# A change to a kernel

A Trainium2 kernel in Tile. Each change is traced through the code before it is run; then its result is given, and at the end why.

## The inputs

From the reference program:

~~~python
kernel_name = 'mk_cond_resid_d4_seqx_r4_9d0153'
~~~

The reference program's inputs, by name, type and shape:

~~~text
x: float32 [32, 64, 1024]
itok_B_78_3631: int32 [32]
itok_B_0_15: int32 [32]
itok_B_1_14: int32 [32]
itok_B_2_6: int32 [32]
L0_cond_log_dt: float32 [64]
L0_cond_C: float32 [64, 64, 2]
L0_cond_log_A_real: float32 [64, 64]
L0_cond_A_imag: float32 [64, 64]
L0_cond_D: float32 [64]
L1_cond_weight: float32 [16, 1024, 1024]
L2_cond_weight: float32 [16, 1024, 1024]
L3_cond_W_gate: float32 [2752, 1024]
L3_cond_W_up: float32 [2752, 1024]
L3_cond_W_down: float32 [1024, 2752]
L3_cond_A_gate: float32 [1, 16, 16, 1024]
L3_cond_B_gate: float32 [1, 16, 2752, 16]
L3_cond_A_up: float32 [1, 16, 16, 1024]
L3_cond_B_up: float32 [1, 16, 2752, 16]
L3_cond_A_down: float32 [1, 16, 16, 2752]
L3_cond_B_down: float32 [1, 16, 1024, 16]
~~~

## The kernel

This version passes the check below. Parts that the changes do not touch are left out, as marked.

~~~python
# ... lines 1 to 4 stand in the diff
from concourse import mybir
from concourse._compat import with_exitstack
F32 = mybir.dt.float32
I32 = mybir.dt.int32
AF = mybir.ActivationFunctionType
# ... lines 10 to 15 stand in the diff
NS = 64
KT = L // P
NCK = 4
BC = B // NCK
TC = BC * H
F = 2752
FM = F // (2 * P)
FH = FM * P
REST = P // 2
BLOCKS = ((0, 2), (2, 6), (6, FM))
MB = 4
MG = 2
NG = FM // MG
EARLY = 16
# ... lines 30 to 36 stand in the diff
QP = KQ * P
# ... lines 38 to 45 stand in the diff
KROW = P + L
TWO_PI = 2.0 * math.pi
MAGIC = 1.5 * 2.0**23
C1 = 6.28125
C2 = float(int((TWO_PI - C1) * 2.0**20) / 2.0**20)
# ... lines 51 to 54 left out
CO_LVAL = 0
# ... lines 56 to 64 left out
def kernel_body(
# ... lines 66 to 73 left out
    ids_lora: bass.AP,
    w1: bass.AP,
    w2: bass.AP,
    wg: bass.AP,
    wu: bass.AP,
    wd: bass.AP,
    ag: bass.AP,
    au: bass.AP,
    ad: bass.AP,
    bgu: bass.AP,
# ... lines 84 to 89 stand in the diff
    nc = tc.nc
    cpool = ctx.enter_context(tc.tile_pool(name="cpool", bufs=1))
    xpool = ctx.enter_context(tc.tile_pool(name="xpool", bufs=2))
    wpool = ctx.enter_context(tc.tile_pool(name="wpool", bufs=ROTATING))
    psum = ctx.enter_context(
        tc.tile_pool(name="psum", bufs=8, space=bass.MemoryType.PSUM)
    )
    dpool = ctx.enter_context(
        tc.tile_pool(name="dpool", bufs=1, space=bass.MemoryType.DRAM)
    )
    def ps_tile(name):
        return psum.tile([P, 512], F32, tag="ps", name=name)
# ... lines 102 to 104 left out
        return xpool.tile([P, KT, TC], F32, tag="x", name=f"x{c}")
    ctx.enter_context(tc.manual_schedule(engines={PE}))
    place = x_tile("_early")
    xs = [x_tile(0)]
# ... lines 109 to 137 left out
        wt = early.pop(0) if own else wpool.tile([P, L], F32, tag="w", name=name)
        w = (w1, w2)[layer]
        load = nc.sync.dma_start(wt, w[bass.ds(e, 1), kt].rearrange("e p f -> p (e f)"))
        return wt, load.ins
    own = {3 * i + 2 for i in range(len(early))}
    held = {}
    def first_weights():
        rotating = [k for k in range(3 * len(early)) if k not in own][:ROTATING]
        last, at_ = [], None
        for k in sorted([*own, *rotating]):
            layer, b = list(layers(0))[k // KT]
            if at_ != k // KT:
                at_, e = k // KT, adapter_id(layer, b, last)
# ... lines 151 to 153 left out
    def weights():
        k = 0
        for layer, b in (at_ for c in range(NCK) for at_ in layers(c)):
            e = None
            for kt in range(KT):
                if k in held:
                    yield held.pop(k)
                else:
                    if e is None:
                        e = adapter_id(layer, b, loads)
                        loads.append(None)
                    wt, loads[-1] = load_weight(e, layer, b, kt, False)
                    yield wt
                k += 1
    stream = weights()
    before = first_weights()
    def fetch(ha):
        for _ in range(FIRST_LOADS if ha == 0 else 1):
            next(before, None)
    convolution(tc, cst, consts, xt, xf, ssm, lens, xs[0], cd, ps_tile, fetch)
# ... lines 174 to 180 stand in the diff
            with tc.issue_after(done_first[0]):
                nc.sync.dma_start(xs[c], xt[:, c])
        n = H // HA // 4
        for q in quarters:
            t = wpool.tile([P, n * HA, KT * BC], F32, tag="w", name=f"cv{c}_{q}")
            with tc.issue_after(done_first[0]):
                nc.sync.dma_start(
                    t.rearrange("p i k -> p (i k)"),
                    cd[c - 1, :, q * n : (q + 1) * n].rearrange("p g e -> p (g e)"),
# ... lines 190 to 200 stand in the diff
    nc.vector.tensor_scalar(
        rowf, il, float(R), cst[:, CO_R : CO_R + 1], ALU.mult, ALU.add
    )
    rows_half = cpool.tile([P, NCK, 2], I32, tag="rowh", name="rows_half")
    nc.vector.tensor_copy(rows_half.rearrange("p c t -> p (c t)"), rowf[:, NCK:])
    rows = cpool.tile([P, NCK, FM + 1], I32, tag="rows", name="rows")
    for c in range(NCK):
        nc.vector.tensor_scalar(
            rows[:, c, :],
            cst[:, CO_OFF : CO_OFF + FM + 1],
            rowf[:, c : c + 1],
# ... lines 212 to 218 stand in the diff
        for kt in range(KT):
            wt = next(stream)
            for s in range(2):
                for i in range(4):
                    nc.tensor.matmul(
                        acc[i * S : (i + 1) * S, s * 256 : (s + 1) * 256],
                        xs[c][:, kt, lo + s * S : lo + (s + 1) * S],
                        wt[:, i * 256 : (i + 1) * 256],
                        start=(kt == 0 and s == 0),
# ... lines 228 to 230 left out
        y = ypool.tile([P, 512], F32, tag="y", name=f"y{layer}_{b}")
        nc.vector.transpose(y, acc)
        cols = xs[c][:, :, lo : lo + H].rearrange("p k (s t) -> p k s t", t=S)
        nc.vector.tensor_add(cols, cols, y.rearrange("p (s k t) -> p k s t", s=2, t=S))
    def adapters(c):
        for layer, b in layers(c):
            yield adapter(layer, b)
    for _ in adapters(0):
# ... lines 239 to 244 stand in the diff
        nc.gpsimd.indirect_dma_start(
            out=t,
            out_offset=None,
            in_=table,
            in_offset=bass.IndirectOffsetOnAxis(ap=at_, axis=0),
        )
    def b_rows(c, piece):
        t = gpool.tile([P, 4, P], F32, tag="bgu", name=f"bgu_{c}_{piece}")
        gather(t.rearrange("p g f -> p (g f)"), bgu, rows[:, c, piece : piece + 1])
        return t
    apool = ctx.enter_context(
        tc.tile_pool(name="apool", bufs=MB // MG, side="right", reuse_waits="tile")
    )
    phase = ExitStack()
    ctx.enter_context(phase)
    qpool = [phase.enter_context(
        tc.tile_pool(name="qpool", bufs=1, side="right", reuse_waits="tile")
    )]
# ... lines 263 to 270 stand in the diff
                    after.enter_context(tc.issue_after(cols[-4]))
                e = nc.values_load(
                    ids_sb[0:1, 2 * B + c * BC + b : 2 * B + c * BC + b + 1],
                    engines=[POOL],
                    min_val=0,
                    max_val=NE - 1,
                )
            load = nc.gpsimd.dma_start(
# ... lines 279 to 287 stand in the diff
        tms[name] = hpool.tile([P, 2 * H], F32, tag=f"tm_{name}", name=f"tm_{name}")
    rest1 = hpool.tile([P, TC], F32, tag="rest1", name="rest1")
    rest2 = hpool.tile([P, 2, TH], F32, tag="rest2", name="rest2")
    def pair(j):
        return slice(2 * R * j, 2 * R * (j + 1))
    def low_rank(at, n, x_of, name):
        ps = ps_tile(f"pl_{name}")[:, : 2 * H]
# ... lines 295 to 305 left out
    def low_rank_down(at, acts, name, tv, last):
        v = gpool.tile([P, 2 * H], F32, tag="tv", name=f"tv_{name}", bufs=2)
        ps = low_rank(at, len(acts), lambda i: acts[i], name)
# ... lines 309 to 316 left out
    def expand(bt, name, groups):
        banks = [ps_tile(f"pe{j}_{name}") for j in range(BC // 2)]
        n = max(at_ for _, at_ in groups) + 1
        for g, (table, at_) in enumerate(groups):
            for j, ps in enumerate(banks):
                nc.tensor.matmul(
                    ps[:, at_ * 2 * H : (at_ + 1) * 2 * H],
                    bt[pair(j), g],
                    tms[table][pair(j)],
                    start=(g == 0),
                    stop=True,
# ... lines 328 to 339 stand in the diff
        nc.vector.tensor_sub(s3, a11, a21)
        nc.vector.tensor_sub(s4, a12, s2)
        return a11, a12, s4, a22, s1, s2, s3
    def stationary(w, n, s):
# ... lines 344 to 351 stand in the diff
        nc.vector.tensor_sub(t3, b22, b12)
        nc.vector.tensor_sub(t4, b21, t2)
# ... lines 354 to 376 stand in the diff
                [wts[m][1] for m in range(MG)],
                [sts[m][:, 0:2] for m in range(MG)],
                [sts[m][:, 2:3] for m in range(MG)],
            ][q]
            n = 1 if q == 3 else 2
            t = qpool[0].tile([P, 2, 4, KQ, P], F32, tag="kept", name=f"kept{q}_{name}", bufs=2)
            a11, a12, a21, a22 = (
                src[m][:, :, k * KQ : (k + 1) * KQ, :] for m in range(MG) for k in range(2)
            )
            sides(a11, a12, a21, a22, *(t[:, :n, i] for i in range(4)))
            nc.gpsimd.dma_start(
                sums[2 * gi + g][2 * q : 2 * q + n].rearrange("j p e -> p j e"),
                t[:, :n].rearrange("p j i k f -> p j (i k f)"),
            )
        def kept_parts():
            d = parts[2 * gi + g]
            for lo, n, at_ in ((0, 1, [wts[m][1][:, 0:1] for m in range(MG)]), (1, 3, sts)):
                to = d[lo : lo + n].rearrange("j p e -> p j e")
                nc.gpsimd.dma_start(
                    to[:, :, : 2 * QP], at_[0][:, :n].rearrange("p j k f -> p j (k f)")
                )
                nc.gpsimd.dma_start(
                    to[:, :, 2 * QP :],
                    at_[1][:, :n, KQ:].rearrange("p j k f -> p j (k f)"),
                )
        for m in range(MG):
            ws = sides_of[m]
            def product(ps, j, start):
                for kt in range(KH):
                    nc.tensor.matmul(
                        ps,
                        ws[j][:, kt, :],
                        xb[j][:, kt, :],
                        start=start and kt == 0,
                        stop=kt == KH - 1,
                        skip_group_check=True,
                    )
            pa, pb, pc = (ps_tile(f"pf{i}_{name}_{m}")[:, :TH] for i in range(3))
# ... lines 415 to 464 stand in the diff
                        nc.tensor.matmul(
                            ps[:, to * TQ : (to + 1) * TQ],
                            w[i][:, k, :],
                            xb[:, j, SLOT[i], k, :],
                            start=start and k == 0 and to == 0,
                            stop=k == KQ - 1,
# ... lines 471 to 496 stand in the diff
            ]
        def quarter(t):
            return [
                t[:, i, :, q * TH : (q + 1) * TH].rearrange("p m (q n) -> p m q n", q=2)
                for i in (0, 1)
                for q in (0, 1)
            ]
# ... lines 504 to 581 stand in the diff
            for t in (0, 1)
        ]
        if c == 0:
            xd = qpool[0].tile([P, 7, KH, TH], F32, tag="xd", name=f"xd_{c}")
            for i, q in enumerate((0, 2, 3)):
                nc.scalar.copy(xd[:, 4 + i], xq[q])
            xb = moving(*xq, *(xd[:, i] for i in range(4)))
            return (xd[:, 4], xd[:, 5], xd[:, 6], *xb[3:])
        xd = qpool[0].tile([P, 7, 7, KQ, TQ], F32, tag="xd", name=f"xd_{c}")
        def q_of(k, t):
            q = xq[2 * k + t].rearrange("p (k s) (t n) -> p k t s n", k=2, t=2)
# ... lines 593 to 640 stand in the diff
                wl = gpool.tile([P, 2, 2, L // 2], F32, tag="lt", name=f"wl_{c}", bufs=1)
                for t in (0, 1):
                    wl_t = wl[:, t].rearrange("p i f -> p (i f)")
# ... lines 644 to 694 stand in the diff
                                *term,
                                start=(s0 == m0 and i == 0 and home[j] % 2 == 0),
# ... lines 697 to 735 stand in the diff
        s1 = ctx.enter_context(tc.tile_pool(name="s1", bufs=1))
        s2 = ctx.enter_context(tc.tile_pool(name="s2", bufs=2))
        s3 = ctx.enter_context(tc.tile_pool(name="s3", bufs=3))
        dram = ctx.enter_context(
            tc.tile_pool(name="kdram", bufs=1, space=bass.MemoryType.DRAM)
        )
        par = s1.tile([P, 6, H], F32, tag="par", name="par")
# ... lines 743 to 749 left out
        def small():
            n_small[0] += 1
            return s1.tile([P, H], F32, tag=f"sm{n_small[0]}", name=f"sm{n_small[0]}")
# ... lines 753 to 950 left out
        ready = [kernels(0), kernels(1)]
# ... lines 952 to 983 left out
def _layouts(np, v):
# ... lines 985 to 991 left out
    ssm = np.stack(
# ... lines 993 to 1000 left out
        axis=1,
    )
    def adapters(w):
        w = w.reshape(NE, KT, 4, S, KT, P)
        return w.transpose(0, 4, 5, 2, 1, 3).reshape(NE, KT, P, L)
    def halves(w, axis):
        w = np.moveaxis(w, axis, 0)
        return w[: 2 * FH].reshape(2, FM, P, -1), w[2 * FH :]
    def hidden(w):
        w, left = halves(w, 0)
        w = w.reshape(2, FM, P, KT, P).transpose(0, 1, 4, 3, 2).reshape(2, FM, P, L)
        left = left.reshape(-1, KT, P).transpose(2, 1, 0)
        return w, left[:, :, :P], left[:, :, P:]
    wg, wg1, wg2 = hidden(v["L3_cond_W_gate"])
    wu, wu1, wu2 = hidden(v["L3_cond_W_up"])
    wr = np.stack([wg1, wu1, np.concatenate([wu2, wg2], axis=2)])
    def quarters(w):
        w = w.reshape(2, NG, MG, P, 2, 2, QP)
        w = np.stack([w[0, :, :, :, 0], w[0, :, :, :, 1], w[1, :, :, :, 1]], axis=1)
# ... lines 1020 to 1029 stand in the diff
    a, left = halves(v["L3_cond_A_down"][0].reshape(NE * R, F), 1)
    a = a.reshape(2, FM, P, NE, R).transpose(3, 2, 0, 1, 4)
    ad = np.zeros((NE, len(BLOCKS), P, 2 * MB, R), np.float32)
    for i, (m0, m1) in enumerate(BLOCKS):
        n = 2 * (m1 - m0)
        ad[:, i, :, :n] = a[:, :, :, m0:m1].reshape(NE, P, n, R)
    left = left.reshape(P + REST, NE, R).transpose(1, 0, 2)
    n = 2 * BLOCKS[0][1]
    ad[:, 0, :, n] = left[:, :P]
    ad[:, 0, REST:, n + 1] = left[:, P:]
    def b_rows(b):
        b, left = halves(b[0].transpose(1, 0, 2).reshape(F, NE * R), 0)
        b = b.reshape(2, NG, MG, P, NE * R).transpose(1, 4, 0, 2, 3)
        return b.reshape(NG, NE * R, 2 * MG, P), left.T
    (bg, bg_left), (bu, bu_left) = b_rows(v["L3_cond_B_gate"]), b_rows(v["L3_cond_B_up"])
    bgu = np.zeros((FM + 1, NE * R, 4, P), np.float32)
# ... lines 1046 to 1052 left out
    half = np.repeat(v["itok_B_2_6"].reshape(2 * NCK, BC // 2), R, axis=1).T
    lora = np.concatenate([lora, np.concatenate([half, half])], axis=1)
    arrays = {
# ... lines 1056 to 1062 left out
        "w1": adapters(v["L1_cond_weight"]),
        "w2": adapters(v["L2_cond_weight"]),
        "wg": wg,
        "wu": wu,
        "wd": wd,
        "ag": ag,
        "au": au,
        "ad": ad,
        "bgu": bgu.reshape((FM + 1) * NE * R, 4 * P),
# ... lines 1072 to 1077 stand in the diff
def kernel(**inputs):
    import numpy as np
    import concourse.bacc as bacc
    from concourse.bass_utils import run_bass_kernel_spmd
    arrays = _layouts(np, {k: np.asarray(a) for k, a in inputs.items()})
# ... lines 1083 to 1098 left out
~~~

## The check

Each version is built for the chip and then run in the instruction-level simulator with its race detector on. The run must end, and the outputs must be finite and agree with the reference within bounds. A version can fail by a data race, a semaphore race, a deadlock, NaN or inf, wrong values, a read of memory that it has not written, or a refusal by the build. The simulator fills memory that was never written with NaN and refuses most reads of bytes that still belong to an earlier tile. Tile gives a tile its slot at its first write; tiles of one tag take their slots in the order in which the code first writes them, while other ready work may be reordered; a deadlock over slots is found when the kernel is built. The race detector takes semaphore waits and drains, with what follows from them, as order. Queue order serves between TensorE's matmuls and transposes, except in the row-tile case below; on another engine it does not order a compute instruction's write after an earlier compute instruction's read, whatever the distance. It also counts as data races, when nothing orders them, two engines on one PSUM bank and 32-partition quadrant, reads included; two matmuls from different row tiles of one tiling mode into one bank and quadrant; and two Pool instructions in which different Q7 cores both read or both write the same 16 partitions, the cores being counted from each operand's start partition. A wait on an engine's compute instruction covers its earlier compute instructions. Most reads of SBUF or PSUM bytes last written under another tensor's name are refused, padding included.

## Change 1, to the kernel above

~~~diff
--- before.py
+++ after.py
@@ -1,4 +1,5 @@
 import math
+from collections import deque
 from contextlib import ExitStack
 import concourse.bass as bass
 import concourse.tile as tile
@@ -10,6 +11,8 @@
 ALU = mybir.AluOpType
 PE = mybir.EngineType.PE
 SP = mybir.EngineType.SP
+DVE = mybir.EngineType.DVE
+ACT = mybir.EngineType.Activation
 POOL = mybir.EngineType.Pool
 P = 128
 B, H, L = 32, 64, 1024
@@ -30,7 +33,7 @@
 FIRST_LOADS = 8
 ROTATING = 9
 HA = 4
-SEG = (2, 4, 2)
+SEG = 2
 TH = TC // 2
 KH = KT // 2
 TQ, KQ = TH // 2, KH // 2
@@ -38,8 +41,6 @@
 R = 16
 S = 32
 NE = 16
-NPIECE = 2 * BC
-AT_GATED, AT_DOWN = 3, 5
 GROUPS = (4, 4, 8, 8, 8, 8, 8, 8, 8)
 HG = max(GROUPS)
 LQ = 32
@@ -84,6 +85,7 @@
     bd: bass.AP,
     wq: bass.AP,
     wr: bass.AP,
+    wd_tile: bass.AP,
     wd_rest: bass.AP,
     out: bass.AP,
 ):
@@ -174,7 +176,15 @@
     for _ in before:
         pass
     came = {}
-    last_add = []
+    later = deque()
+    def fill(us):
+        while later and later[0][0] <= us:
+            cost, f = later.popleft()
+            us -= cost
+            f()
+    def flush():
+        while later:
+            later.popleft()[1]()
     def bring(c, quarters):
         if quarters[0] == 0:
             xs.append(x_tile(c))
@@ -190,11 +200,16 @@
                 )
             came[q] = t
     def take(c, quarters):
-        n = H // 4
+        n, half = H // 4, KT * BC // 2
         for q in quarters:
-            xv = xs[c].rearrange("p k (b h) -> p (k b) h", h=H)[:, :, q * n : (q + 1) * n]
-            with tc.issue_after(last_add[-1]):
-                nc.vector.tensor_add(xv, xv, came.pop(q).rearrange("p i k -> p k i"))
+            t = came.pop(q)
+            for i in (0, 1):
+                def add(q=q, t=t, i=i):
+                    rows_ = slice(i * half, (i + 1) * half)
+                    xv = xs[c].rearrange("p k (b h) -> p (k b) h", h=H)
+                    xv = xv[:, rows_, q * n : (q + 1) * n]
+                    nc.vector.tensor_add(xv, xv, t.rearrange("p i k -> p k i")[:, rows_])
+                later.append((1.0, add))
     il = cpool.tile([P, 3 * NCK], I32, tag="il", name="il")
     nc.sync.dma_start(il, ids_lora)
     rowf = cpool.tile([P, 3 * NCK], F32, tag="rowf", name="rowf")
@@ -212,7 +227,7 @@
             None,
             ALU.add,
         )
-    ypool = ctx.enter_context(tc.tile_pool(name="ypool", bufs=2, reuse_waits="tile"))
+    ypool = ctx.enter_context(tc.tile_pool(name="ypool", bufs=1, reuse_waits="tile"))
     def adapter(layer, b):
         c, lo = b // BC, (b % BC) * H
         acc = ps_tile(f"pa{layer}_{b}")
@@ -239,6 +254,7 @@
         pass
     done_first = [loads[-1]]
     first.close()
+    ctx.enter_context(tc.manual_schedule(engines={DVE, ACT}))
     hpool = ctx.enter_context(tc.tile_pool(name="hpool", bufs=1, reuse_waits="tile"))
     gpool = ctx.enter_context(tc.tile_pool(name="gpool", bufs=2, reuse_waits="tile"))
     def gather(t, table, at_):
@@ -263,8 +279,8 @@
     sums = [dpool.tile([7, P, 4 * QP], F32, tag=f"sums{i}", name=f"sums{i}") for i in range(2 * NG)]
     parts = [dpool.tile([4, P, 3 * QP], F32, tag=f"parts{i}", name=f"parts{i}") for i in range(2 * NG)]
     cols = []
-    def columns(table, c, n, name, tag):
-        raw = gpool.tile([P, BC, n, R], F32, tag=tag, name=f"raw_{name}", bufs=1)
+    def columns(table, c, n, name):
+        raw = gpool.tile([P, BC, n, R], F32, tag="raw", name=f"raw_{name}", bufs=1)
         for b in range(BC):
             with ExitStack() as after:
                 if len(cols) > 3:
@@ -279,9 +295,11 @@
                 raw[:, b], table[bass.ds(e, 1)].rearrange("e p n r -> (e p) n r")
             )
             cols.append(load.ins)
-        t = gpool.tile([P, n, BC, R], F32, tag="at", name=f"at_{name}", bufs=1)
-        nc.scalar.copy(t, raw.rearrange("p b n r -> p n b r"))
-        return t.rearrange("p n b r -> p n (b r)")
+        def in_order():
+            t = gpool.tile([P, n, BC, R], F32, tag="at", name=f"at_{name}", bufs=1)
+            nc.scalar.copy(t, raw.rearrange("p b n r -> p n b r"))
+            return t.rearrange("p n b r -> p n (b r)")
+        return in_order
     FIRST, SECOND = slice(0, P // 2), slice(P // 2, P)
     tms = {}
     for name in "gu":
@@ -328,12 +346,13 @@
                     skip_group_check=True,
                 )
         lt = gpool.tile([P, 4, TC], F32, tag="lt", name=f"lt_{name}", bufs=1)
-        for j, ps in enumerate(banks):
-            nc.scalar.copy(
-                lt[:, :n, 2 * H * j : 2 * H * (j + 1)],
-                ps[:, : n * 2 * H].rearrange("p (i t) -> p i t", i=n),
-            )
-        return lt
+        def take_over():
+            for j, ps in enumerate(banks):
+                nc.scalar.copy(
+                    lt[:, :n, 2 * H * j : 2 * H * (j + 1)],
+                    ps[:, : n * 2 * H].rearrange("p (i t) -> p i t", i=n),
+                )
+        return lt, take_over
     def sides(a11, a12, a21, a22, s1, s2, s3, s4):
         nc.vector.tensor_add(s1, a21, a22)
         nc.vector.tensor_sub(s2, s1, a11)
@@ -344,8 +363,6 @@
         a11, a12, a21, a22 = (w[i][:, k, :n, :] for i in (0, 1) for k in (0, 1))
         s1, s2, s4 = (s[:, i, :n, :] for i in range(3))
         return sides(a11, a12, a21, a22, s1, s2, a21, s4)
-    def s_tile(pool, name):
-        return pool.tile([P, 3, KH, P], F32, tag="s", name=f"s_{name}")
     def moving(b11, b12, b21, b22, t1, t2, t3, t4):
         nc.vector.tensor_sub(t1, b12, b11)
         nc.vector.tensor_sub(t2, b22, t1)
@@ -354,23 +371,23 @@
         return b11, b21, b22, t4, t1, t2, t3
     def low_rank_of(c, gi, g):
         name = f"{c}_{gi}_{g}"
-        lt = expand(b_rows(c, 2 * gi + g), name, [("gu"[g], i) for i in range(4)])
-        return lt.rearrange("p (i m) t -> p i m t", i=2)
-    def halves(c, gi, g, o, xb, between):
+        lt, copy = expand(b_rows(c, 2 * gi + g), name, [("gu"[g], i) for i in range(4)])
+        return lt.rearrange("p (i m) t -> p i m t", i=2), copy
+    def halves_sides(gi, g, m):
+        name = f"{gi}_{g}_{m}"
+        wt = []
+        for i in (0, 1):
+            t = wpool.tile([P, 2, KH, P], F32, tag="w", name=f"wf{i}_{name}")
+            nc.sync.dma_start(
+                t.rearrange("p k s f -> p (k s f)"), (wg, wu)[g][i, MG * gi + m]
+            )
+            wt.append(t)
+        st = qpool[0].tile([P, 3, KH, P], F32, tag=f"s{m}", name=f"s_{name}")
+        return wt, st, stationary(wt, KH, st)
+    def halves(c, gi, g, o, xb, sides0, behind, also=lambda: None):
         name = f"{c}_{gi}_{g}"
-        w = (wg, wu)[g]
-        lt = low_rank_of(c, gi, g)
-        wts, sts, sides_of = [], [], []
-        for m in range(MG):
-            wt = []
-            for i in (0, 1):
-                t = wpool.tile([P, 2, KH, P], F32, tag="w", name=f"wf{i}_{name}_{m}")
-                nc.sync.dma_start(t.rearrange("p k s f -> p (k s f)"), w[i, MG * gi + m])
-                wt.append(t)
-            st = s_tile((gpool, qpool[0])[m], f"{name}_{m}")
-            wts.append(wt)
-            sts.append(st)
-            sides_of.append(stationary(wt, KH, st))
+        lt, copy_lt = low_rank_of(c, gi, g)
+        wts, sts, sides_of = ([x] for x in sides0)
         def kept(q):
             src = [
                 [wts[m][0] for m in range(MG)],
@@ -415,50 +432,66 @@
             c11, c12, c21, c22 = (
                 o[:, i, m, t * TH : (t + 1) * TH] for i in (0, 1) for t in (0, 1)
             )
-            u = gpool.tile([P, TH], F32, tag="u", name=f"u_{name}_{m}")
+            u, v = (
+                gpool.tile([P, 2 * TQ], F32, tag=f"u{i}", name=f"u{i}_{name}_{m}", bufs=1)
+                for i in range(2)
+            )
             product(pa, 0, True)
             nc.scalar.copy(u, pa)
             product(pb, 5, True)
-            nc.scalar.copy(c22, pb)
-            nc.vector.tensor_add(u, c22, u)
+            nc.scalar.copy(v, pb)
+            nc.vector.tensor_add(u, v, u)
+            if m == 0:
+                copy_lt()
+                for at_, x in zip((wts, sts, sides_of), halves_sides(gi, g, 1)):
+                    at_.append(x)
+                kept_parts()
+                also()
+            else:
+                fill(1.3)
             product(pc, 6, True)
             nc.vector.tensor_add(c22, pc, u)
+            if m == 1:
+                fill(1.3)
             product(pb, 4, True)
             nc.vector.tensor_add(c22, pb, c22)
-            if m == 0:
-                kept_parts()
             kept(2 * m)
             product(pa, 1, False)
             nc.scalar.copy(c11, pa)
             product(pb, 2, False)
             nc.vector.tensor_add(c12, pb, u)
+            kept(2 * m + 1)
             product(pc, 3, False)
             nc.vector.tensor_add(c21, pc, u)
-            kept(2 * m + 1)
             o_m = o[:, :, m]
-            done = nc.vector.tensor_add(o_m, o_m, lt[:, :, m])
-            between()
-        last_add.append(done.ins)
-    def quarters(c, gi, g, o, xb, between):
+            nc.vector.tensor_add(o_m, o_m, lt[:, :, m])
+        return behind()
+    def quarters(c, gi, g, o, xb, _, behind, also=lambda: None):
         name = f"{c}_{gi}_{g}"
-        lt = low_rank_of(c, gi, g)
+        lt, copy_lt = low_rank_of(c, gi, g)
         at_sums = {0: 0, 1: 1, 6: 2, 3: 3, 4: 4, 5: 5, 2: 6}
         at_parts = {6: 0, 4: 1, 5: 2, 2: 3}
         raw = {0: 0, 1: 1, 3: 2}
-        def load(j):
-            tb = wpool.tile([P, 3, KQ, P], F32, tag="w", name=f"wb{j}_{name}")
-            src = wq[2 * gi + g, raw[j]] if j in raw else parts[2 * gi + g][at_parts[j]]
-            nc.sync.dma_start(tb.rearrange("p i k f -> p (i k f)"), src)
-            ta = wpool.tile([P, 4, KQ, P], F32, tag="w", name=f"wa{j}_{name}")
-            nc.sync.dma_start(
-                ta.rearrange("p i k f -> p (i k f)"), sums[2 * gi + g][at_sums[j]]
-            )
-            a11, a12, a22 = (tb[:, i] for i in range(3))
-            s1, s2, s3, s4 = (ta[:, i] for i in range(4))
-            return a11, a12, s4, a22, s1, s2, s3
-        def unit(js):
+        def load(js):
+            bs, as_ = [], []
+            for j in js:
+                t = wpool.tile([P, 3, KQ, P], F32, tag="w", name=f"wb{j}_{name}")
+                src = wq[2 * gi + g, raw[j]] if j in raw else parts[2 * gi + g][at_parts[j]]
+                nc.sync.dma_start(t.rearrange("p i k f -> p (i k f)"), src)
+                bs.append(t)
+            for j in js:
+                t = wpool.tile([P, 4, KQ, P], F32, tag="w", name=f"wa{j}_{name}")
+                nc.sync.dma_start(
+                    t.rearrange("p i k f -> p (i k f)"), sums[2 * gi + g][at_sums[j]]
+                )
+                as_.append(t)
+            return [
+                [b[:, 0], b[:, 1], a[:, 3], b[:, 2], a[:, 0], a[:, 1], a[:, 2]]
+                for a, b in zip(as_, bs)
+            ]
+        def unit(js, start, mid, copies=None):
             n = len(js)
-            ws = [load(j) for j in js]
+            ws = load(js)
             def product(ps, i, start):
                 for w, j, to in zip(ws, js, range(n)):
                     for k in range(KQ):
@@ -471,26 +504,38 @@
                             skip_group_check=True,
                         )
             js_ = "".join(map(str, js))
-            banks = [ps_tile(f"pq{i}_{name}_{js_}")[:, : n * TQ] for i in range(5 - n)]
-            pa, pb, pc, pd = (banks + banks[1:2])[:4]
+            banks = [ps_tile(f"pq{i}_{name}_{js_}")[:, : n * TQ] for i in range(4)]
+            pa, pb, pc, pd = banks
             t = gpool.tile([P, 4, 2 * TQ], F32, tag="t", name=f"t_{name}_{js_}", bufs=1)
             c11, c12, c21, c22 = (t[:, i, : n * TQ] for i in range(4))
-            u = gpool.tile([P, 2 * TQ], F32, tag="u", name=f"u_{name}_{js_}")[:, : n * TQ]
+            u, v = (
+                gpool.tile([P, 2 * TQ], F32, tag=f"u{i}", name=f"u{i}_{name}_{js_}", bufs=1)[
+                    :, : n * TQ
+                ]
+                for i in range(2)
+            )
+            fill(start)
             product(pa, 0, True)
             nc.scalar.copy(u, pa)
             product(pb, 5, True)
-            nc.scalar.copy(c22, pb)
-            nc.vector.tensor_add(u, c22, u)
+            nc.scalar.copy(v, pb)
+            if copies:
+                copies()
+            nc.vector.tensor_add(u, v, u)
             product(pc, 6, True)
             nc.vector.tensor_add(c22, pc, u)
             product(pd, 4, True)
             nc.vector.tensor_add(c22, pd, c22)
+            if callable(mid):
+                mid()
+            else:
+                fill(mid)
             product(pa, 1, False)
             nc.scalar.copy(c11, pa)
-            for i in (3, 2) if n == 1 else (2, 3):
-                ps, to = ((pd, c12), (pc, c21))[i - 2]
-                product(ps, i, False)
-                nc.vector.tensor_add(to, ps, u)
+            product(pc, 3, False)
+            nc.vector.tensor_add(c21, pc, u)
+            product(pd, 2, False)
+            nc.vector.tensor_add(c12, pd, u)
             return [
                 t[:, :, i * TQ : (i + 1) * TQ].rearrange("p (m q) n -> p m q n", m=2)
                 for i in range(n)
@@ -504,78 +549,102 @@
         add = nc.vector.tensor_add
         c11, c12, c21, c22 = quarter(o)
         l11, l12, _, _ = quarter(lt)
-        p1, p6 = unit((0, 5))
-        add(c12, p1, p6)
+        (p1,) = unit((0,), 0.9, 0.0, copy_lt)
+        nc.scalar.copy(c12, p1)
+        also()
         add(c11, p1, l11)
-        p2, p7 = unit((1, 6))
+        p6, p7 = unit((5, 6), 1.3, 1.3)
+        add(c12, c12, p6)
         add(c21, c12, p7)
+        def l12_():
+            add(c12, c12, l12)
+            fill(0.6)
+        p5, p4 = unit((4, 3), 0.5, l12_)
+        add(c22, c21, p5)
+        add(c21, c21, p4)
+        add(c12, c12, p5)
+        p2, p3 = unit((1, 2), 0.0, lambda: add(o[:, 1], o[:, 1], lt[:, 1]))
         add(c11, c11, p2)
-        between()
-        p5, p3 = unit((4, 2))
-        add(c22, c21, p5)
-        add(c12, c12, p5)
         add(c12, c12, p3)
-        (p4,) = unit((3,))
-        add(c12, c12, l12)
-        add(c21, c21, p4)
-        done = add(o[:, 1], o[:, 1], lt[:, 1])
-        last_add.append(done.ins)
-        between()
-    def gated(c, gi, xb, between):
+        return behind()
+    def gated(c, gi, xb, sides0, between, behind):
         f = quarters if c else halves
         act = apool.tile([P, 2, MG, TC], F32, tag="act", name=f"act_{c}_{gi}")
-        f(c, gi, 0, act, xb, lambda: between(2 * gi))
-        sg = gpool.tile([P, 2, MG, TC], F32, tag="cu", name=f"sg_{c}_{gi}", bufs=1)
+        sides0 = f(c, gi, 0, act, xb, sides0, lambda: c or halves_sides(gi, 1, 0))
+        between(2 * gi)
+        def silu():
+            for i in (0, 1):
+                nc.scalar.activation(act[:, i], act[:, i], AF.Silu)
+        up = gpool.tile([P, 2, MG, TC], F32, tag="cu", name=f"up_{c}_{gi}", bufs=1)
+        sides0 = f(c, gi, 1, up, xb, sides0, behind, silu)
+        act_d = apool.tile([P, MG, 4, TH], F32, tag="actd", name=f"actd_{c}_{gi}")
+        ab = []
+        def times_up(i):
+            nc.vector.tensor_mul(act[:, i], act[:, i], up[:, i])
+        def moving_act(m):
+            a = act[:, :, m]
+            q = [a[:, h, t * TH : (t + 1) * TH] for h in (0, 1) for t in (0, 1)]
+            ab.append(moving(*q, *(act_d[:, m, j] for j in range(4))))
         for i in (0, 1):
-            nc.scalar.activation(sg[:, i], act[:, i], AF.Sigmoid)
-            nc.vector.tensor_mul(act[:, i], act[:, i], sg[:, i])
-        up = gpool.tile([P, 2, MG, TC], F32, tag="cu", name=f"up_{c}_{gi}", bufs=1)
-        f(c, gi, 1, up, xb, lambda: between(2 * gi + 1))
-        for i in (0, 1):
-            nc.vector.tensor_mul(act[:, i], act[:, i], up[:, i])
-        return act
+            later.append((1.2, lambda i=i: times_up(i)))
+        for m in range(MG):
+            later.append((1.7, lambda m=m: moving_act(m)))
+        return act, ab, sides0
     def rest(c):
         bt = b_rows(c, 2 * NG)
-        for i in range(3):
+        wts, pss = [], []
+        def load():
+            i = len(wts)
             wt = wpool.tile([P, KT, P], F32, tag="w", name=f"wr{i}_{c}")
             nc.sync.dma_start(wt.rearrange("p k f -> p (k f)"), wr[i])
-            if i == 2:
-                lt = expand(bt, f"{c}_rest", (("g", 0), ("u", 1), ("u", 2), ("g", 2)))
-                nc.vector.tensor_add(cs[0], pss[0], lt[:, 0])
-                nc.vector.tensor_add(cs[1], pss[1], lt[:, 1])
-                nc.scalar.activation(rest1, cs[0], AF.Sigmoid)
-                nc.vector.tensor_mul(rest1, rest1, cs[0])
-                nc.vector.tensor_mul(rest1, rest1, cs[1])
-            elif i == 0:
-                pss = []
-                cr = s_tile(gpool, f"cr_{c}")
-                cs = [cr[:, j].rearrange("p k f -> p (k f)") for j in range(3)]
+            wts.append(wt)
+        def products():
+            i = len(pss)
             ps = ps_tile(f"pr{i}_{c}")
             for kt in range(KT):
                 nc.tensor.matmul(
                     ps,
-                    wt[:, kt, :],
+                    wts[i][:, kt, :],
                     xs[c][:, kt, :],
                     start=(kt == 0),
                     stop=(kt == KT - 1),
                 )
             pss.append(ps)
-        v, up = cs[2], cs[0]
-        nc.vector.tensor_add(v, pss[2], lt[:, 2])
+        load()
+        if c == 0:
+            products()
+            nc.scalar.copy(rest1, pss[0])
+            yield
+        load()
+        yield
+        if c:
+            products()
+            nc.scalar.copy(rest1, pss[0])
+        yield
+        products()
+        lt, copy = expand(bt, f"{c}_rest", (("g", 0), ("u", 1), ("u", 2), ("g", 2)))
+        copy()
+        nc.vector.tensor_add(lt[:, 0], lt[:, 0], rest1)
+        nc.vector.tensor_add(lt[:, 1], pss[1], lt[:, 1])
+        nc.scalar.activation(rest1, lt[:, 0], AF.Silu)
+        nc.vector.tensor_mul(rest1, rest1, lt[:, 1])
+        load()
+        products()
+        v, up = lt[:, 2], lt[:, 3]
+        nc.vector.tensor_add(v, pss[2], v)
         nc.scalar.copy(up[SECOND], v[FIRST])
         a = rest2.rearrange("p i t -> p (i t)")
         nc.gpsimd.memset(a[FIRST], 0.0)
-        nc.scalar.activation(a[SECOND], v[SECOND], AF.Sigmoid)
-        nc.vector.tensor_mul(a[SECOND], a[SECOND], v[SECOND])
+        nc.scalar.activation(a[SECOND], v[SECOND], AF.Silu)
         nc.vector.tensor_mul(a[SECOND], a[SECOND], up[SECOND])
+        yield
     SLOT = (0, 2, 3, 6, 4, 5, 1)
-    def prepare(c, name):
+    def prepare(c, name, at):
         x_c = xs[c]
-        at = columns(ag if name == "g" else au, c, KT, f"{name}_{c}", "cu")
         ps = low_rank(at, KT, lambda i: x_c[:, i, :], f"{name}_{c}")
         nc.vector.tensor_mul(tms[name], ps, bmask)
-        if name == "g":
-            return None
+    def moving_of(c):
+        x_c = xs[c]
         xq = [
             x_c[:, k * KH : (k + 1) * KH, t * TH : (t + 1) * TH]
             for k in (0, 1)
@@ -593,48 +662,105 @@
             return [q[:, i] for i in (0, 1)]
         def at_(j):
             return [xd[:, j, 2 * i : 2 * i + 2] for i in (0, 1)]
-        for i in (0, 1):
+        def halves_of(i):
             b11, b12, b21, b22 = (q_of(k, t)[i] for k in (0, 1) for t in (0, 1))
             moving(b11, b12, b21, b22, *(at_(j)[i] for j in (4, 5, 6, 3)))
             for j, q in zip(range(3), (b11, b21, b22)):
                 nc.scalar.copy(at_(j)[i], q)
         b11, b12, b21, b22, t1, t2, t4 = (xd[:, :, i] for i in range(7))
-        moving(b11, b12, b21, b22, t1, t2, b12, t4)
-        return xd
-    def ffn(c, xb, others):
+        return (
+            xd,
+            lambda: halves_of(0),
+            lambda: halves_of(1),
+            lambda: (
+                nc.vector.tensor_sub(t1, b12, b11),
+                nc.vector.tensor_sub(t2, b22, t1),
+                nc.vector.tensor_sub(b12, b22, b12),
+            ),
+            lambda: nc.vector.tensor_sub(t4, b21, t2),
+        )
+    kept_back = []
+    def store():
+        while kept_back:
+            c, h = kept_back.pop()
+            for ht in (h, h + KH):
+                nc.scalar.dma_start(out[c, ht], xs[c][:, ht, :])
+    def ffn(c, xb, sides0, others):
         x_c = xs[c]
-        ready = None
-        due = [0, 0]
-        def other(share, of=4 * (NG - 1) * AT_GATED + (KH + 1) * AT_DOWN):
-            due[0] += share * NPIECE
-            while due[1] * of < due[0]:
+        more_come = c + 1 < NCK
+        def other(us=0.0):
+            if more_come:
+                fill(us)
                 next(others, None)
-                due[1] += 1
-        came_at = [0]
         def between(i):
-            if i >= 2:
-                other(AT_GATED)
-            elif c + 1 < NCK:
-                came_at[0] += 1
-                if came_at[0] == 1:
-                    bring(c + 1, (0, 1))
-                if came_at[0] == 3:
-                    take(c + 1, (0, 1))
-                    bring(c + 1, (2, 3))
-        rest(c)
+            if i > 2:
+                if i == 3:
+                    flush()
+                other(5.0)
+            elif more_come and i < 2:
+                bring(c + 1, (2 * i, 2 * i + 1))
+                take(c + 1, (2 * i, 2 * i + 1))
+        left = rest(c)
+        if c == 0:
+            next(left)
         tv = None
         for block, (m0, m1) in enumerate(BLOCKS):
             last = m1 == FM
             n = 2 * (m1 - m0) + (0 if block else 2)
-            acts = []
-            for gi in range(m0 // MG, m1 // MG):
-                acts.append(gated(c, gi, xb, between))
-            at = columns(ad[:, block, :, :n], c, n, f"d{block}_{c}", "t")
+            at = columns(ad[:, block, :, :n], c, n, f"d{block}_{c}")
+            todo = deque((h, s0) for h in range(KH) for s0 in range(m0, m1, SEG))
+            down = {}
+            def down_sides():
+                nonlocal sides0
+                if not todo:
+                    if c == 0 and not last and sides0 is None:
+                        sides0 = halves_sides(m1 // MG, 0, 0)
+                    return
+                h, s0 = todo.popleft()
+                name = f"{c}_{block}_{h}_{s0}"
+                wt = wpool.tile([P, 2, 2, SEG, P], F32, tag="w", name=f"wd_{name}")
+                nc.sync.dma_start(
+                    wt.rearrange("p i k s f -> p (i k s f)"), wd[h, s0 // SEG]
+                )
+                st = gpool.tile([P, 3, SEG, P], F32, tag="s", name=f"s_{name}")
+                down[h, s0] = stationary([wt[:, 0], wt[:, 1]], SEG, st)
+            acts, ab = [], []
+            groups = range(m0 // MG, m1 // MG)
+            for gi in groups:
+                end = gi == groups[-1]
+                def behind():
+                    if end:
+                        down_sides()
+                    elif c == 0:
+                        return halves_sides(gi + 1, 0, 0)
+                act, ab_, sides0 = gated(c, gi, xb, sides0, between, behind)
+                acts.append(act)
+                ab.append(ab_)
+                if end:
+                    flush()
+                    if block:
+                        other()
+                else:
+                    between(2 * gi + 1)
+            if block == 0:
+                next(left)
+                between(1)
+                next(left)
+                flush()
+            for _ in left:
+                pass
+            at = at()
+            down_sides()
+            if block == 0:
+                wl = gpool.tile([P, KH, 3, P], F32, tag="cu", name=f"wm_{c}", bufs=1)
+                nc.sync.dma_start(wl[:, :, :2], wd_tile)
+                nc.vector.tensor_sub(wl[:, :, 2], wl[:, :, 0], wl[:, :, 1])
             if c == 0 and last:
                 phase.close()
                 qpool[0] = ctx.enter_context(
                     tc.tile_pool(name="qpool1", bufs=1, side="right", reuse_waits="tile")
                 )
+            ab = [x for ab_ in ab for x in ab_]
             tiles = [act[:, :, m] for act in acts for m in range(MG)]
             ins = [act[:, i, :] for i in (0, 1) for act in tiles]
             if last:
@@ -644,51 +770,35 @@
                     gather(wl_t[FIRST], bd, rows_half[FIRST, c, t : t + 1])
                     with tc.issue_after(done_first[0]):
                         nc.sync.dma_start(wl_t[SECOND], wd_rest)
-                nc.vector.tensor_sub(wl[:, 1, 0], wl[:, 1, 0], wl[:, 1, 1])
+                if more_come:
+                    table = columns(ag, c + 1, KT, f"g_{c + 1}")
             elif block == 0:
                 ins += [rest1, rest2.rearrange("p i t -> p (i t)")]
-            ab = []
-            for i, act in enumerate(tiles):
-                if i % MG == 0:
-                    t3 = apool.tile([P, MG, 4, TH], F32, tag="actd", name=f"actd_{c}_{m0 + i}")
-                q = [act[:, h, t * TH : (t + 1) * TH] for h in (0, 1) for t in (0, 1)]
-                ab.append(moving(*q, *(t3[:, i % MG, j] for j in range(4))))
             for h in range(KH):
                 name = f"{c}_{block}_{h}"
-                if last and h >= KH - 2 and c + 1 < NCK:
-                    for _ in others:
-                        pass
-                    ready = prepare(c + 1, "gu"[h - KH + 2])
+                if last and h > 1 and more_come:
+                    prepare(c + 1, "gu"[h - 2], ready)
                 banks = [ps_tile(f"po{j}_{name}") for j in range(4)]
                 home = {0: 0, 5: 1, 6: 2, 4: 3, 1: 4, 3: 5, 2: 6}
                 pss = [banks[home[j] // 2][:, home[j] % 2 * TH :][:, :TH] for j in range(7)]
-                for s0 in range(m0, m1, SEG[block]):
-                    nt = min(SEG[block], m1 - s0)
-                    end = s0 + nt == m1
-                    more = int(end and block == 0)
-                    at_ = s0 + (block > 0)
-                    wt = []
-                    for i in (0, 1):
-                        t = wpool.tile([P, 2, KH, P], F32, tag="w", name=f"wd{i}_{name}_{s0}")
-                        nc.sync.dma_start(
-                            t[:, :, : nt + more], wd[i, h, :, :, at_ : at_ + nt + more]
-                        )
-                        wt.append(t)
-                    if more:
-                        w = [t[:, 0, nt] for t in wt]
-                        less = wt[0][:, 1, nt]
-                        nc.vector.tensor_sub(less, *w)
-                        tails = {1: (w[0], 0), 3: (w[1], 0), 4: (w[1], 1), 2: (less, 1)}
+                for s0 in range(m0, m1, SEG):
+                    end = s0 + SEG == m1
+                    ws = down.pop((h, s0))
+                    tails = {}
+                    if block == 0:
+                        w = [wl[:, h, i] for i in range(3)]
+                        tails = {1: (w[0], 0), 3: (w[1], 0), 4: (w[1], 1), 2: (w[2], 1)}
                     elif end and last:
+                        if h == 0:
+                            nc.vector.tensor_sub(wl[:, 1, 0], wl[:, 1, 0], wl[:, 1, 1])
                         w = [[wl[:, t, i, h * P : (h + 1) * P] for i in (0, 1)] for t in (0, 1)]
                         tails = {1: (w[0][0], 0), 3: (w[0][1], 0), 4: (w[1][1], 1), 2: (w[1][0], 1)}
-                    ws = stationary(wt, nt, s_tile(gpool, f"{name}_{s0}"))
                     for j in (0, 5, 6, 4, 1, 3, 2):
-                        terms = [(ws[j][:, i, :], ab[s0 - m0 + i][j]) for i in range(nt)]
-                        if end and (more or last) and j in tails:
+                        terms = [(ws[j][:, i, :], ab[s0 - m0 + i][j]) for i in range(SEG)]
+                        if j in tails:
                             w, t = tails[j]
                             a = rest2[:, t] if last else rest1[:, t * TH : (t + 1) * TH]
-                            terms.insert(nt if s0 == m0 else 0, (w, a))
+                            terms.insert(SEG if s0 == m0 else 0, (w, a))
                         for i, term in enumerate(terms):
                             nc.tensor.matmul(
                                 pss[j],
@@ -697,39 +807,55 @@
                                 stop=(end and i == len(terms) - 1),
                                 skip_group_check=True,
                             )
+                    down_sides()
+                    if s0 == m0 and (block == 1 or (last and h == 0)):
+                        other()
                     if h == 0 and s0 == m0:
                         tv = low_rank_down(at, ins, f"d{block}_{c}", tv, last)
+                    if s0 == m0 and last and h and more_come:
+                        if h < KH - 1:
+                            ready = table()
+                        if h == 1:
+                            table = columns(au, c + 1, KT, f"u_{c + 1}")
+                        steps[h]()
                 u = gpool.tile([P, 3, TH], F32, tag="t", name=f"uo_{name}", bufs=1)
                 p1, p2, p3, p4, p5, p6, p7 = pss
                 x11, x12, x21, x22 = (
                     x_c[:, h + i * KH, t * TH : (t + 1) * TH] for i in (0, 1) for t in (0, 1)
                 )
                 u1, u2, u3 = (u[:, i] for i in range(3))
+                add = nc.vector.tensor_add
                 nc.scalar.copy(u1, p1)
-                nc.vector.tensor_add(u2, p6, u1)
-                nc.vector.tensor_add(u3, p7, u2)
-                nc.vector.tensor_add(x22, p5, x22)
-                nc.vector.tensor_add(x12, p5, x12)
-                nc.vector.tensor_add(x22, x22, u3)
-                nc.vector.tensor_add(x12, x12, u2)
-                nc.vector.tensor_add(x11, p2, x11)
-                nc.vector.tensor_add(x11, x11, u1)
-                nc.vector.tensor_add(x12, p3, x12)
-                nc.vector.tensor_add(x21, p4, x21)
-                nc.vector.tensor_add(x21, x21, u3)
+                store()
+                add(x11, p2, x11)
+                add(u2, p6, u1)
+                add(u3, p7, u2)
+                add(x22, p5, x22)
+                add(x12, p5, x12)
+                add(x21, p4, x21)
+                add(x12, p3, x12)
+                if last and h == KH - 1 and more_come:
+                    steps[KH]()
+                add(x22, x22, u3)
+                add(x12, x12, u2)
+                add(x11, x11, u1)
+                add(x21, x21, u3)
                 if last:
-                    for i in (0, 1):
-                        ht = h + i * KH
-                        nc.scalar.dma_start(out[c, ht], x_c[:, ht, :])
-                if block == 0 and h == 1 and c + 1 < NCK:
-                    take(c + 1, (2, 3))
-                if block == 1 or (last and h < KH - 3):
-                    other(AT_DOWN)
-        return ready
-    prepare(0, "g")
-    xb = prepare(0, "u")
+                    kept_back.append((c, h))
+                if (block == 1 and h < KH - 1) or (last and h == 0):
+                    other()
+                if last and h == 0 and more_come:
+                    steps = moving_of(c + 1)
+        if not more_come:
+            store()
+        return steps[0] if more_come else None
+    for name in "gu":
+        prepare(0, name, columns(ag if name == "g" else au, 0, KT, f"{name}_0")())
+    sides0 = halves_sides(0, 0, 0)
+    xb = moving_of(0)
     for c in range(NCK):
-        xb = ffn(c, xb, adapters(c + 1) if c + 1 < NCK else iter(()))
+        xb = ffn(c, xb, sides0, adapters(c + 1) if c + 1 < NCK else iter(()))
+        sides0 = None
 def convolution(tc, cst, consts, xt, xf, ssm, lens, x0, cd, ps_tile, fetch):
     nc = tc.nc
     with ExitStack() as ctx:
@@ -1020,10 +1146,9 @@
         return np.concatenate([w[:, :, 0, :, 0], w[:, :, 0, :, 1], w[:, :, 1, :, 1]], axis=3)
     wq = np.stack([quarters(wg), quarters(wu)], axis=1).reshape(2 * NG, 3, P, 3 * QP)
     wd, left = halves(v["L3_cond_W_down"], 1)
-    wd = wd.reshape(2, FM, P, 2, KH, P).transpose(3, 4, 2, 0, 1, 5)
-    left1 = np.zeros((2, KH, P, 2, 1, P), np.float32)
-    left1[:, :, :, 0, 0] = left[:P].reshape(P, 2, KH, P).transpose(1, 2, 0, 3)
-    wd = np.concatenate([wd[..., : BLOCKS[0][1], :], left1, wd[..., BLOCKS[0][1] :, :]], axis=4)
+    wd = wd.reshape(2, FM // SEG, SEG, P, 2, KH, P).transpose(5, 1, 3, 4, 0, 2, 6)
+    wd = wd.reshape(KH, FM // SEG, P, 4 * SEG * P)
+    wd_tile = left[:P].reshape(P, 2, KH, P).transpose(0, 2, 1, 3)
     def a_columns(a):
         return a[0].reshape(NE, R, KT, P).transpose(0, 3, 2, 1)
     ag, au = a_columns(v["L3_cond_A_gate"]), a_columns(v["L3_cond_A_up"])
@@ -1072,6 +1197,7 @@
         "bd": bd,
         "wq": wq,
         "wr": wr.reshape(3, P, L),
+        "wd_tile": wd_tile,
         "wd_rest": v["L3_cond_W_down"][:, F - REST :].T,
     }
     return {k: cont(a) for k, a in arrays.items()}
~~~

### Trace

1. The diff, hunk by hunk.
 - Imports and constants: `deque`, `DVE`, `ACT`, and `SEG = 2`. `NPIECE`, `AT_GATED` and `AT_DOWN` go.
 - New input `wd_tile`.
 - A `later` queue with `fill`/`flush`. `take` now queues its adds instead of emitting them after `last_add`.
 - `ypool` drops to `bufs=1`. `manual_schedule(engines={DVE, ACT})` is entered after `first.close()`.
 - `columns` uses tag `raw` and returns a deferred copy into tag `at`. `expand` returns a deferred copy into `lt`.
 - `halves` takes its first sides from `halves_sides` (tags `w`, `s0`, `s1`) and uses `u0`, `u1`.
 - `quarters` has new units (0), (5,6), (4,3), (1,2) with four banks each.
 - `gated` uses Silu in place, with queued products and moving sides. `rest` becomes a generator.
 - `moving_of` returns steps. `store` with `kept_back` defers the output DMAs.
 - `ffn` has a new loop with `down_sides` (tags `w`, `s`), `wl` in tag `cu`, and counted `other()` calls.
 - Layouts: `wd` is repacked per h and segment, and `wd_tile` is added.

2. Layouts. FM = 2752 // 256 = 10, NG = 5, MG = 2. `wd` is reshaped to (2, 5, 2, P, 2, 4, P), and the transpose (5,1,3,4,0,2,6) gives (h, seg, p, i, k, s, f) for a tile declared `[P, 2, 2, SEG, P]`. `stationary([wt[:, 0], wt[:, 1]], ...)` reads `w[i][:, k]`, so the tile's first 2 stands for i in the call. Which data axis comes first? Axis 4 of the reshaped array is the output half (L split as 2, KH, P) and axis 0 is the hidden half. The input order is (hidden half 0, seg 1, s 2, p 3, out half 4, h 5, f 6). The result is (h, seg, p, out half, hidden half, s, f). The old `wd` was transposed (3,4,2,0,1,5), so its first index was the output half and the next was h. `wd[i, h]` with tile axis k as hidden half gave the same meaning: i is the output half and k the hidden half. It closes.

3. `wd_tile` is (P, KH, 2, P) after transpose (0,2,1,3) of (P, 2, KH, P), and is loaded into `wl[:, :, :2]`. Tails use w0, w1 and w0-w1, as the old `less` did. These bytes are written before use, so this closes.

4. Do the 16 adapters of the next chunk all run? The blocks hold gi {0}, {1,2}, {3,4}. `between` with i > 2 gives i = 3, 4, 6, 7, 8: five calls. The end-of-block `other()` adds two. The call after `down_sides` adds four in block 1 and one at last, h = 0. The call at the end of h adds three in block 1 and one at last, h = 0. The total is 5+2+5+4 = 16, against 2 layers x BC = 8. The last of them precedes `steps = moving_of(c + 1)`, so this closes.

5. Deferred work on `cu` with `bufs=1`. `times_up` of gi must be emitted before `up` of gi+1 is written. After gi = 1, `i == 3` flushes. After gi = 3 in c < 3, `other(5.0)` pops 1.2+1.2+1.7. In c = 3, `other` fills nothing, but unit (5,6) of gi = 4, g = 0 has two `fill(1.3)`, each popping one 1.2 entry. `up_3_4` comes later. For `wm_{c}`, `flush()` comes first. Closed.

6. Tags `s` (2), `raw` (1), `at` (1). Two `down` tiles are live, and the third is requested only after the first's seven product groups. g's `at` is built at h = 1, used by `prepare` at h = 2, and only then does `ready = table()` build u's. Closed.

7. PSUM has 8 banks. In `quarters`, `expand` holds 4, then pa and pb make 6 before `copies()` frees 4, and pc and pd follow. In `rest`, pss[1] plus 4 makes 5. Closed. Tag `bgu` (2) for c = 0: `bt` holds one for all of block 0, and each gated half uses and frees the other. Closed.

8. `w` has nine slots. The heaviest stretch in c = 0 is two `wf` pairs plus two `cv` tiles, 6. In c > 0 it is two `cv` tiles plus 4 of a unit, 6. Closed.

9. Tag `x` has `bufs=2`. Who reads x_c last? The output DMAs. `kept_back.append((c, h))` stands after `store()` in each h, so h's DMA is emitted in the next h. After last, h = 3, the entry (c, 3) stays, because the end of `ffn` calls `store()` only `if not more_come`. For c = 0 the pair (0, 3) is therefore emitted inside ffn(1).

10. Where in ffn(1)? The next `store()` comes in block 0, h = 0, after `nc.scalar.copy(u1, p1)`. Before that, in gi = 0, `between(0)` runs `bring(2, (0, 1))`, which does `xs.append(x_tile(2))` and `nc.sync.dma_start(xs[c], xt[:, c])`. The live x tiles then are x0, with rows 3 and 7 still to be stored, and x1, the chunk in work. x2 is a third tile in two slots, so its first write must wait until x0 is released, that is, for the deferred DMAs.

11. Can the wait be met? `take(2, (0, 1))` queues adds on x2. The first may be emitted by a `fill` in g = 1 of gi = 0, since unit (5,6)'s `fill(1.3)` covers cost 1.0. At the latest `flush()` at the group's end emits all of them. The same flush then emits `times_up` and `moving_act`, queued behind them. With DVE under manual schedule, the VectorE stream stays in code order: add on x2, then `moving_act`, then the rest.
 - The add waits for the x2 load.
 - The load waits for x0's slot, hence for `nc.scalar.dma_start(out[0, 3], ...)`.
 - That DMA is on the ACT stream, also manual, behind `nc.scalar.copy(u1, p1)` of block 0, h = 0.
 - That copy waits for down matmuls whose operands `ab[...]` come from `moving_act`, behind the add.
 The cycle closes.

12. Could an escape exist? The store could run early only if ACT were reordered, but `manual_schedule(engines={DVE, ACT})` covers the issuing engine. In the before-version the DMAs for all h stood inside their own h, so x0 had no readers left when x2 was brought. Could ffn(0) meet this first? It brings x1 with only x0 live. The `_early` placeholder's release is in left-out lines, but it is unchanged and was brought past in the same way. So the cycle first appears at chunk 1.

13. Other places, briefly. `ypool` with one buffer only serialises transpose and add, both on VectorE in code order. `nc.scalar.activation(..., AF.Silu)` is a listed ScalarE function. `xd` of c+1 is first written after the last gated group of c has used its own.

14. Weighing: numbers, counts and the other tags close. The one fault is the output store of the last h carried across the chunk boundary, while its x slot is demanded earlier in code order. It holds on every schedule with VectorE and ScalarE in order, and it is a slot cycle, which is found at build. The forecast is a deadlock.

Verdict before the run: it deadlocks (chance of passing: 7 in 100).

### Result

The version deadlocked.

~~~text
DeadlockException: Deadlock detected!
Tile x2_8079 (needed by I-8080, InstDMACopy from kernel.py::192) is waiting for a slot of tag 'x' of pool 'xpool' (bufs=2); all of that tag's slots are held by x0_73, x1_3454.
Tile raw_d1_1_8611 (needed by I-8622, InstDMACopy from kernel.py::294) is waiting for a slot of tag 'raw' of pool 'gpool' (bufs=1); all of that tag's slots are held by raw_d0_1_7763.
Tile bgu_1_3_8928 (needed by I-8931, InstDMACopy from kernel.py::261) is waiting for a slot of tag 'bgu' of pool 'gpool' (bufs=2); all of that tag's slots are held by bgu_1_10_8336, bgu_1_2_8701.
Tile wa3_1_0_1_8213 (needed by I-8214, InstDMACopy from kernel.py::484) is waiting for a slot of tag 'w' of pool 'wpool' (bufs=9); all of that tag's slots are held by cv2_0_8081, cv2_1_8083, wa4_1_0_1_8211, wa5_1_0_1_8156, wa6_1_0_1_8158, wb3_1_0_1_8209, wb4_1_0_1_8207, wb5_1_0_1_8152, wb6_1_0_1_8154.
Tile wm_1_8425 (needed by I-8426, InstDMACopy from kernel.py::756) is waiting for a slot of tag 'cu' of pool 'gpool' (bufs=1); all of that tag's slots are held by up_1_0_8085.
If the tiles on a line above must be live at the same time, raise bufs= for their tag or give some of them another tag.
  line 1217, in kernel: with tile.TileContext(nc) as tc:
~~~

## Trying a fix

Steps 9 to 11 found this fault. `x2_8079` is the third tile of tag `x` with `bufs=2`; `x0_73` awaits the store kept back for `(0, 3)`, and `x1_3454` is in work. The repair can emit that store before `bring` requests `x2`.

~~~diff
--- before.py
+++ after.py
@@ -699,4 +699,5 @@
                 other(5.0)
             elif more_come and i < 2:
+                store()
                 bring(c + 1, (2 * i, 2 * i + 1))
                 take(c + 1, (2 * i, 2 * i + 1))
~~~

The two DMAs of `(c - 1, 3)` now precede the new x load in code and depend only on VectorE adds of the earlier chunk, so the x slot comes free without the next down product. Chunk 0 finds `kept_back` empty, and the last chunk needs no fourth slot. The `raw`, `bgu`, `w` and `cu` lines look like waiters behind the same cycle. A second slot cycle or a race that the deadlock hid remains the main risk. Chance of passing: 82 in 100.

The patched version passed the check.

The run confirms that the slot cycle of tag `x` is gone and that the check finds no second fault behind it; the patched version was not run on a chip. The patch cures the fault. The moved DMAs do not depend "only on VectorE adds": they also keep their place in the ScalarE stream, behind the copies of group 0, g = 0, of the chunk in work, but none of those waits on the new x tile. It gives up deferring two chunks' last stores, `(0, 3)` and `(1, 3)`, into the next chunk's h = 0. An unconditional `store()` at the end of `ffn` would be another place. Counting `_early`, `x2_8079` is not "the third tile of tag `x`"; it is the third chunk's.

## Why change 1 failed

The rule, from the code and the message, is that the work that frees a slot must not itself depend on the work that waits for that slot, through data or through the kept order of an engine. Here the store that frees x0 stood on ScalarE behind a copy that needs `moving_act`, and `moving_act` stood on VectorE behind the add that waits for x2. With `manual_schedule(engines={DVE, ACT})` both streams keep code order, so neither can step past its wait. The kernel before the change issued the output DMAs inside their own h, and so the x slot never waited on work that itself waits for that slot.

On a chip. The build stops while the instructions are being ordered, so no program exists and nothing reaches a chip.

The trace in hindsight. The forecast was right. Steps 9 to 11 decided it, and they hold. The nine `w` tiles held include those of units (5, 6) and (4, 3) of group 0, g = 1, with wa3 waiting. This likely means that VectorE already stood at the first x2 add, popped by the `fill(1.3)` of step 11. Step 8's six is the least needed, and the nine held are likely loads issued ahead. Step 12 leaned on left-out lines for `_early`; the message shows chunk 0 ordered past it. The patched version passed, which bears out that the other waiting tags followed from this one cycle.

To carry over. When a change defers the last readers of a rotating tile past a loop boundary while fixing engine order, check that they can run without any work that waits for the next tile to need the slot, counting the kept order of each engine. Emitting them before that tile is brought in, as the patch does, is one way.
